# A change to a kernel

A Trainium2 kernel in raw Bass. Each change is traced through the code before it is run; then its result is given, and at the end why.

## The inputs

From the reference program:

~~~python
kernel_name = 'mk_vit_tower_d1_tok_img768_r4_b39f22'
~~~

The reference program's inputs, by name, type and shape:

~~~text
x: float32 [64, 3, 96, 96]
L0_tok_W: float32 [192, 768]
L0_tok_b: float32 [192]
L0_attn_log_slope: float32 [12]
L0_attn_Wq: float32 [192, 192]
L0_attn_Wk: float32 [192, 192]
L0_attn_Wv: float32 [192, 192]
L0_attn_Wo: float32 [192, 192]
L0_attn_Wg1: float32 [192, 16]
L0_attn_Wg2: float32 [16, 192]
L0_attn_ln_w: float32 [192]
L0_attn_ln_b: float32 [192]
L0_ffn_gate_w: float32 [8, 192]
L0_ffn_w13: float32 [8, 1024, 192]
L0_ffn_w2: float32 [8, 192, 512]
L0_ffn_norm_w: float32 [8, 192]
~~~

## The kernel

This version passes the check below. Parts that the changes do not touch are left out, as marked.

~~~python
from contextlib import ExitStack
import numpy as np
import concourse.bass as bass
from concourse import mybir
F32 = mybir.dt.float32
F32R = mybir.dt.float32r
BF16 = mybir.dt.bfloat16
I32 = mybir.dt.int32
ALU = mybir.AluOpType
ACT = mybir.ActivationFunctionType
AX_X = mybir.AxisListType.X
P = 128
# ... lines 13 to 15 left out
NTOK = B_IMG * SEQ
FEAT = PATCH * PATCH * CH_IN
KC = FEAT // P
D = 192
HALF = D // 2
# ... lines 21 to 26 left out
BLK = 2 * SEQ
CB = 4
CHUNK = CB * BLK
NCHUNK = NTOK // CHUNK
TC = 96
NTC = NTOK // TC
CT = CHUNK // TC
PAIRS = 3
E = 8
HID = 512
HC = HID // P
CAP = 720
SP_ = 120
SJ = CAP // SP_
MOV = CAP // 2
ROW = E + D
TAIL = D - P
# ... lines 44 to 54 stand in the diff
NCONST = _at
def constants():
    c = np.zeros((P, NCONST), np.float32)
    p = np.arange(P)
    c[:, _C["ident"]] = np.eye(P)
    c[:, _C["tri"]] = p[:, None] < p[None, :]
    c[:, _C["mask"]] = np.stack([p % 32 < 16, p % 32 >= 16], 1)
    m, n = np.arange(BLK)[:, None], np.arange(BLK)[None, :]
    keep = (n >= m) & (n // SEQ == m // SEQ)
# ... lines 64 to 72 stand in the diff
    c[:, _C["part"]] = p[:, None]
    return c
def build(nc, xT, wT, b, ls, wq, wkg, wv, wg2, wo, lnw, lnb, gwT, w13T, w2T, nwT, const, out):
    table = nc.dram_tensor("table", [NTOK, TROW], F32).ap()
    rows = nc.dram_tensor("rows", [NTOK, D], F32).ap()
    with ExitStack() as ctx:
        def sb(name, shape, dt=F32):
            return ctx.enter_context(nc.sbuf_tensor(name, shape, dt))
        def sem(name):
            return ctx.enter_context(nc.semaphore(name))
        def need(eng, s, value):
            if not (isinstance(value, int) and value <= 0):
                eng.wait_ge(s, value)
# ... lines 86 to 95 left out
        lnw_s = sb("lnw_s", [P, D])
# ... lines 97 to 104 left out
        hold2 = sb("hold2", [P, 2 * NTC * SP_ // 2 + 2 * NTC * E * SJ])
# ... lines 106 to 126 left out
        h2 = sb("h2", [TC, NTC, D])
        y1 = sb("y1", [TC, CT, D])
        y2 = sb("y2", [TC, CT, D])
# ... lines 130 to 139 left out
        ve3 = sb("ve3", [TC, CT])
        rms = sb("rms", [TC, NTC])
        xf = sb("xf", [TC, CT, D])
        xfT = sb("xfT", [HALF, 2, CT, TC])
        lgT = hold2[0:E, NTC * SP_:NTC * SP_ + NTOK]
        zrow = sb("zrow", [TC, NTC, ROW])
        top = sb("top", [TC, NTC])
        ex = sb("ex", [TC, E, NTC])
        probs = sb("probs", [TC, E, NTC])
# ... lines 149 to 165 stand in the diff
        hot_p = hold2[0:TC, 0:2 * NTC * SP_ // 2].bitcast(BF16).rearrange("p (c s) -> p c s", s=SP_)
        at = 2 * NTC * SP_ // 2
        hot_e = hold2[0:TC, at:at + 2 * NTC * E * SJ].bitcast(BF16).rearrange("p (c x s) -> p c x s", x=2, s=E * SJ)
        tok_of = sb("tok_of", [SP_, 2 * E * SJ])
        token = sb("token", [SP_, E * SJ])
        empty = sb("empty", [SP_, E * SJ])
        gather_at = sb("gather_at", [SP_, E * SJ], I32)
        add_at = sb("add_at", [SP_, E * SJ], I32)
        act_h = hold1[:, 0:HC * CAP].rearrange("p (c n) -> p c n", c=HC)
        silu_g = [hold1[:, HC * CAP + s * MOV:HC * CAP + (s + 1) * MOV] for s in range(2)]
# ... lines 176 to 183 left out
        zin = [sb("zin0", [SP_, SJ, TROW]),
               hold3[0:SP_, at:at + SJ * TROW].rearrange("p (j d) -> p j d", j=SJ)]
        zA_hi = sb("zA_hi", [P, CAP], F32R)
        zA_lo = sb("zA_lo", [P, CAP], F32R)
        zB = sb("zB", [P, CAP], F32R)
        wslot = [sb(f"wslot{u}", [SP_, SJ]) for u in range(2)]
        yo = [hold0[0:SP_, u * SJ * D:(u + 1) * SJ * D].rearrange("p (j d) -> p j d", j=SJ) for u in range(2)]
        gi = [sb(f"gi{u}", [SP_, SJ], I32) for u in range(2)]
        si = sb("si", [SP_, SJ], I32)
        bank = [ctx.enter_context(nc.psum_tensor(f"bank{i}", [P, 512], F32)) for i in range(5)]
        trio = ctx.enter_context(nc.psum_tensor("trio", [P, 3, 512], F32))
# ... lines 195 to 199 left out
        ps_l = bank[4]
        ps_d = bank[4]
# ... lines 202 to 229 left out
        ring_taken = sem("ring_taken")
# ... lines 231 to 234 left out
        go_ready = sem("go_ready")
# ... lines 236 to 241 left out
        y1_ready = sem("y1_ready")
        y2_ready = sem("y2_ready")
        h2_ready = sem("h2_ready")
# ... lines 245 to 247 left out
        rstd2_ready = sem("rstd2_ready")
        xf_ready = sem("xf_ready")
        ssq_ready = sem("ssq_ready")
        ve3_ready = sem("ve3_ready")
        rms_ready = sem("rms_ready")
        zn_ready = sem("zn_ready")
        lg_turned = sem("lg_turned")
        ex_ready = sem("ex_ready")
        probs_exp = sem("probs_exp")
# ... lines 257 to 262 stand in the diff
        weights_ready = sem("weights_ready")
        base_ready = sem("base_ready")
        table_out = sem("table_out")
        base_out = sem("base_out")
        we_in = [sem(f"we_in{u}") for u in range(2)]
        w2_in = [sem(f"w2_in{u}") for u in range(2)]
        rows_in = [[sem(f"rows_in{u}{half}") for half in range(2)] for u in range(2)]
        gi_ready = sem("gi_ready")
        si_ready = sem("si_ready")
        w_hi = sem("w_hi")
# ... lines 273 to 276 left out
        wslot_ready = sem("wslot_ready")
        g_done = sem("g_done")
        u_done = sem("u_done")
        silu_ready = sem("silu_ready")
        a_ready = sem("a_ready")
        ffn_done = sem("ffn_done")
        y_ready = sem("y_ready")
        added = sem("added")
        def apart(eng):
# ... lines 286 to 291 stand in the diff
            return cst[0:rows, _C[name]]
        def colt(name):
            return col(name, TC)
        W_LOADS = 13
        FULL = ("v1", "q0", "v2", "q1", "k1", "v3", "k0", "g0", "t0", "v0", "t2", "g1", "lg")
        ITEMS = {0: ("q0", "q1", "k1", "k0", "g0", "v0", "g1"),
                 1: tuple(n for n in FULL if n not in ("t0", "t2", "lg")),
                 NCHUNK: ("v1", "v2", "v3", "t0", "t2", "lg"), NCHUNK + 1: ("t0", "t2", "lg")}
        BEFORE = len(ITEMS[0]) + len(ITEMS[1])
        def ring(s, w, name):
            if isinstance(s, int) and s < 2:
                n = ITEMS[s].index(name) + (len(ITEMS[0]) if s else 0)
                return n, n % 2
            if isinstance(s, int) and s >= NCHUNK:
                n = BEFORE + len(FULL) * (NCHUNK - 2) + ITEMS[s].index(name)
                n += len(ITEMS[NCHUNK]) if s > NCHUNK else 0
                return n, n % 2
            i = FULL.index(name)
            return len(FULL) * (s - 2) + BEFORE + i, (len(FULL) * w + BEFORE + i) % 2
        def items_before(s, w):
            return ring(s, w, ITEMS[s][0] if isinstance(s, int) and s in ITEMS else FULL[0])[0]
        SINCE_K, SINCE_V = 3, 1
        def steps_of(eng, step):
            step(0, 0)
            step(1, 1)
            with eng.Fori(1, NCHUNK // 2) as it:
                step(2 * it, 0)
                step(2 * it + 1, 1)
            step(NCHUNK, 0)
            step(NCHUNK + 1, 1)
        def parts_of(s):
            if not isinstance(s, int):
                return True, True, True
            return s < NCHUNK, 1 <= s <= NCHUNK, s >= 2
        block = ctx.enter_context(nc.Block())
        @block.sync
        def _(sp):
# ... lines 329 to 344 left out
            sp.dma_start(lnw_s[:, :], lnw.partition_broadcast(P)).then_inc(w_in, 16)
# ... lines 346 to 359 left out
            sp.dma_start(h2[:, :, :], rows.rearrange("(t p) d -> p t d", p=TC)).then_inc(rows_back, 16)
            sp.wait_ge(ones_set, 3)
            sp.dma_start(out[NTOK:NTOK + CAP, :].rearrange("(p j) d -> p j d", j=SJ),
# ... lines 363 to 373 left out
            with sp.Fori(0, NCHUNK) as c:
# ... lines 375 to 379 left out
            sp.wait_ge(av_done, CB * NCHUNK)
# ... lines 381 to 385 left out
            sp.dma_start(out[0:NTOK, :].rearrange("(t p) d -> p t d", p=TC), h2[:, :, :]).then_inc(base_out, 16)
# ... lines 387 to 391 left out
        def _(pool):
# ... lines 393 to 412 left out
            with pool.Fori(0, NTC) as t:
                pool.tensor_tensor(h2[:, bass.ds(t, 1), :], h2[:, bass.ds(t, 1), :], lnb_s[0:TC, :].unsqueeze(1),
                                   ALU.add).then_inc(hb_ready, 1)
            pool.wait_ge(hb_ready, NTC)
            def pool_step(s, w):
                project, attend, after = parts_of(s)
                r = s - 2
                if project and after:
                    pool.wait_ge(energy_done, CB * (s - 1))
                    take_chunk(s, w)
# ... lines 423 to 428 stand in the diff
                                       ALU.mult).then_inc(y2_ready, 1)
# ... lines 430 to 435 stand in the diff
                    pool.wait_ge(ve3_ready, r + 1)
# ... lines 437 to 442 stand in the diff
                need(pool, wslot_ready, e - 1)
                pool.tensor_copy(gi[u][:, :], gather_at[:, bass.ds(e * SJ, SJ)]).then_inc(gi_ready, 1)
                index_copied = in_register(pool, e + 1)
                apart(pool)
                pool.wait_ge(gi_ready, index_copied)
                for j in range(SJ):
                    pool.indirect_dma_start(out=zin[u][:, j, :], out_offset=None, in_=table,
                                            in_offset=bass.IndirectOffsetOnAxis(ap=gi[u][:, j:j + 1], axis=0),
                                            bounds_check=NTOK - 1, oob_is_err=True).then_inc(
                                                rows_in[u][j // (SJ // 2)], 16)
            def add_rows(e, u):
# ... lines 454 to 458 left out
                for j in range(SJ):
# ... lines 460 to 462 left out
                    pool.indirect_dma_start(out=out, in_=yo[u][:, j, :], in_offset=None,
                                            out_offset=bass.IndirectOffsetOnAxis(ap=si[:, j:j + 1], axis=0),
                                            bounds_check=NTOK + CAP - 1, oob_is_err=True,
                                            compute_op=ALU.add).then_inc(added, 16)
            pool.wait_ge(table_out, 16 * (2 * NCHUNK + 1))
# ... lines 468 to 484 left out
        def _(act):
            act.wait_ge(c_in, 16)
            act.wait_ge(w_in, 16 * W_LOADS)
            for hh in range(HEADS):
                act.activation(decay[:, hh, :], col("diff", BLK), ACT.Exp,
                               scale=ls_s[:, hh:hh + 1]).then_inc(exp_ready, 1)
            def xnT_out(it):
                for u in range(RING):
                    t = RING * it + u
                    act.wait_ge(xn_turned, t + 1)
                    act.activation(xnT[:, :, bass.ds(t * P, P)],
                                   ps_t[u][0:HALF, 0:2 * P].rearrange("p (f n) -> p f n", f=2),
                                   ACT.Copy).then_inc(xnT_ready, 1)
# ... lines 498 to 500 left out
            def act_step(s, w):
                project, attend, after = parts_of(s)
                r = s - 2
                def item(name):
                    before, at = ring(s, w, name)
                    act.wait_ge(ring_full, before + 1)
                    return ps_ring[at]
                def q_out(f):
                    src = item(f"q{f}")
                    for odd in range(2):
                        ins = act.activation(qm[w][f][:, odd, :], src[0:HALF, 0:CHUNK], ACT.Silu,
                                             scale=cst[0:HALF, _C["mask"].start + odd:_C["mask"].start + odd + 1])
                    ins.then_inc(ring_taken, 1)
                def k_out(f):
                    src = item(f"k{f}")
                    if f:
                        act.activation(g1[w][HALF:HALF + G, :], src[HALF:HALF + G, 0:CHUNK],
                                       ACT.Copy).then_inc(g1_ready, 1)
                    act.activation(kT[w][f][:, :], src[0:HALF, 0:CHUNK], ACT.Silu).then_inc(ring_taken, 1)
                def v_out(i):
                    act.activation(vp[i % 2][:, :, :].rearrange("p j (x d) -> p j x d", d=HD)[:, :, 0:4:3, :],
                                   item(f"v{i}")[0:BLK, 0:D].rearrange("p (j x d) -> p j x d", x=2, d=HD),
                                   ACT.Silu).then_inc(ring_taken, 1)
                def gate_out(f):
                    src = item(f"g{f}")
                    if f == 0 and after:
                        act.wait_ge(go_ready, CB * (s - 1))
                    act.activation(gate[w][:, f, :], src[0:HALF, 0:CHUNK], ACT.Tanh,
                                   scale=0.5).then_inc(ring_taken, 1)
                def turned_out(u0, n):
                    act.activation(xfT[:, :, u0:u0 + n, :],
                                   item(f"t{u0}")[0:HALF, 0:n * 2 * TC].rearrange("p (f u n) -> p f u n", f=2, n=TC),
                                   ACT.Copy).then_inc(ring_taken, 1)
                if attend:
# ... lines 535 to 537 left out
                if attend:
# ... lines 539 to 542 left out
                if attend:
# ... lines 544 to 547 left out
                if after:
# ... lines 549 to 551 left out
                if after:
# ... lines 553 to 555 left out
                if after:
# ... lines 557 to 560 left out
                    act.activation(lgT[:, bass.ds(CHUNK * r, CHUNK)], item("lg")[0:E, 0:CHUNK],
                                   ACT.Copy).then_inc(ring_taken, 1)
                    act.wait_ge(rms_ready, r + 1)
                    for u in range(CT):
                        act.activation(zrow[:, bass.ds(CT * r + u, 1), E:ROW].squeeze(1), xf[:, u, :], ACT.Copy,
                                       scale=rms[:, bass.ds(CT * r + u, 1)]).then_inc(zn_ready, 1)
            act_step(0, 0)
            xnT_out(ROUNDS - 1)
            act_step(1, 1)
            with act.Fori(1, NCHUNK // 2) as it:
                act_step(2 * it, 0)
                act_step(2 * it + 1, 1)
            act_step(NCHUNK, 0)
            act_step(NCHUNK + 1, 1)
            act.wait_ge(ex_ready, 1)
            act.activation(probs[:, :, :], ex[:, :, :], ACT.Exp).then_inc(probs_exp, 1)
            def z_hi_out(e, i):
                act.wait_ge(z_turned, 4 * e + i + 1)
                cols = slice(i // 2 * MOV, (i // 2 + 1) * MOV)
                act.activation((zB if i % 2 else zA_hi)[:, cols], ps_z[i % 2][:, 0:MOV], ACT.Copy).then_inc(z_hi, 1)
            def w_hi_out(e, u, i):
                if i == 0:
                    act.wait_ge(we_in[u], 16 * 3 * (half_of(e, u) + 1))
                    need(act, u_done, 8 * e)
                hi, raw, nw = ((wA_hi, wA, nwA), (wB_hi, wB, nwB))[i]
                act.activation(hi[:, :], raw, ACT.Copy, scale=nw[:, bass.ds(e, 1)]).then_inc(w_hi, 1)
            def silus(e):
                for s in range(2 * HC):
                    act.wait_ge(g_done, 8 * e + s + 1)
                    need(act, a_ready, 8 * e + s - 1)
                    act.activation(silu_g[s % 2], ps_g[s % 2][:, 0:MOV], ACT.Silu).then_inc(silu_ready, 1)
            def weigh(e, u, j):
# ... lines 593 to 596 left out
                act.activation(yo[u][:, j, :], ps_y[j % 2][0:SP_, 0:D], ACT.Copy,
                               scale=wslot[u][:, j:j + 1]).then_inc(y_ready, 1)
            def between(e, u):
                z_hi_out(e + 1, 0)
                z_hi_out(e + 1, 1)
                weigh(e, u, 0)
                weigh(e, u, 1)
                z_hi_out(e + 1, 2)
                z_hi_out(e + 1, 3)
                w_hi_out(e + 1, 1 - u, 0)
                weigh(e, u, 2)
                w_hi_out(e + 1, 1 - u, 1)
                for j in range(3, SJ):
                    weigh(e, u, j)
                silus(e + 1)
            w_hi_out(0, 0, 0)
            w_hi_out(0, 0, 1)
            for i in range(4):
                z_hi_out(0, i)
            silus(0)
            between(0, 0)
            with act.Fori(0, E // 2 - 1) as it:
                between(2 * it + 1, 1)
                between(2 * it + 2, 0)
            for j in range(SJ):
                weigh(E - 1, 1, j)
        @block.vector
        def _(dve):
            dve.wait_ge(w_in, 16 * W_LOADS)
            def norm_round(it):
                for u in range(RING):
                    t = RING * it + u
                    dve.wait_ge(embed_done, t + 1)
                    dve.tensor_tensor(h[:, bass.ds(t, 1), :].squeeze(1), ps_h[u][:, 0:D], b_s[:, :],
                                      ALU.add).then_inc(h_ready, 1)
# ... lines 632 to 638 left out
                dve.tensor_scalar(ve[:, :], mv[:, :, 1], EPS_LN, None, ALU.add).then_inc(ve_ready, 1)
                dve.wait_ge(rstd_ready, it + 1)
                for u in range(RING):
                    t = RING * it + u
                    need(dve, xn_turned, t - RING + 1)
                    dve.tensor_scalar(xn[u][:, :], h[:, bass.ds(t, 1), :].squeeze(1), mv[:, u, 0:1],
                                      rstd[:, u:u + 1], ALU.subtract, ALU.mult).then_inc(xn_ready, 1)
# ... lines 646 to 649 left out
            dve.tensor_tensor(decay[:, :, :], decay[:, :, :],
                              col("keep", BLK).unsqueeze(1).broadcast_to([BLK, HEADS, BLK]),
                              ALU.mult).then_inc(decay_ready, 1)
            dve.tensor_scalar(wo_h[:, :, :], wo_s[:, :, :], 0.5, None, ALU.mult).then_inc(woh_ready, 1)
            dve.wait_ge(decay_ready, 1)
            decay_v = decay[:, :, :].rearrange("p (f j x) n -> p f j (x n)", f=2, j=PAIRS)
            def dve_step(s, w):
                project, attend, after = parts_of(s)
                c, r = s - 1, s - 2
                def mask_out(i):
                    if attend:
# ... lines 661 to 666 stand in the diff
                        if i == 0:
                            dve.wait_ge(ring_taken, items_before(s, w))
                        dve.wait_ge(av_done, CB * c + i + 1)
                        dve.scalar_tensor_tensor(gos[1 - w][:, :, cols], gate[1 - w][:, :, cols], 1.0,
                                                 ps_o[0:HALF, 0:2 * BLK].rearrange("p (f n) -> p f n", f=2),
                                                 ALU.add, ALU.mult).then_inc(go_ready, 1)
                mask_out(0)
                if after:
                    for u in range(CT):
                        t = CT * r + u
                        apart(dve)
                        dve.wait_ge(wo_done, CT * r + max(u + 1, 2))
                        dve.bn_stats(stw[:, u, :], ps_w[u]).then_inc(stw_ready, 1)
                        stats_there = in_register(dve, t + 1)
                        apart(dve)
                        dve.wait_ge(stw_ready, stats_there)
                        dve.bn_aggr(mvw[:, u, :], stw[:, u, :]).then_inc(mvw_ready, 1)
                    dve.wait_ge(mvw_ready, CT * (r + 1))
                    dve.tensor_scalar(vew[:, :], mvw[:, :, 1], EPS_LN, None, ALU.add).then_inc(vew_ready, 1)
                    dve.wait_ge(rstdw_ready, r + 1)
# ... lines 687 to 692 stand in the diff
                    for u in range(CT):
                        t = CT * r + u
                        apart(dve)
                        dve.wait_ge(h2_ready, r + 1)
                        dve.bn_stats(sth[:, u, :], h2[:, bass.ds(t, 1), :].squeeze(1)).then_inc(st2_ready, 1)
                        stats_there = in_register(dve, t + 1)
                        apart(dve)
                        dve.wait_ge(st2_ready, stats_there)
                        dve.bn_aggr(mv2[:, u, :], sth[:, u, :]).then_inc(mv2_ready, 1)
                    dve.wait_ge(mv2_ready, CT * (r + 1))
                    dve.tensor_scalar(ve2[:, :], mv2[:, :, 1], EPS_LN, None, ALU.add).then_inc(ve2_ready, 1)
                gate_mul(1)
                mask_out(2)
                if after:
# ... lines 707 to 709 left out
                    for u in range(CT):
                        dve.tensor_scalar(xf[:, u, :], h2[:, bass.ds(CT * r + u, 1), :].squeeze(1), mv2[:, u, 0:1],
                                          rstd2[:, u:u + 1], ALU.subtract, ALU.mult).then_inc(xf_ready, 1)
                gate_mul(2)
                mask_out(3)
                gate_mul(3)
                if after:
                    dve.wait_ge(ssq_ready, CT * (r + 1))
                    dve.tensor_scalar(ve3[:, :], ssq[:, :], 1.0 / D, EPS_FFN / 4, ALU.mult,
                                      ALU.add).then_inc(ve3_ready, 1)
            steps_of(dve, dve_step)
            links = [0]
            def link(ins):
                links[0] += 1
                ins.then_inc(route_step, 1)
                dve.wait_ge(route_step, links[0])
            def per_expert(a):
                return a.unsqueeze(1).broadcast_to([TC, E, NTC])
            def by_tile(a):
                return a.rearrange("p e t -> p t e")
            def per_tile(name):
                return colt(name).unsqueeze(2).broadcast_to([TC, E, NTC])
            lg = ps_l[0:TC, 0:E * NTC].rearrange("p (t e) -> p e t", e=E)
            dve.wait_ge(lg_turned, 2)
# ... lines 734 to 748 stand in the diff
            link(dve.tensor_tensor(cnt[:, :, :], hot[:, 0, :, :], hot[:, 1, :, :], ALU.add))
            link(dve.tensor_tensor_scan(upto[:, :, :].rearrange("p e t -> p (e t)"), colt("reset"),
                                        cnt[:, :, :].rearrange("p e t -> p (e t)"), 0.0, ALU.mult, ALU.add))
            dve.tensor_tensor(upto[:, :, :], upto[:, :, :], cnt[:, :, :], ALU.subtract).then_inc(counts_ready, 1)
            link(dve.tensor_tensor(top[:, :], best[:, 0, :], best[:, 1, :], ALU.add))
# ... lines 754 to 792 stand in the diff
            link(dve.scalar_tensor_tensor(token[:, :], tile_of, float(TC), part_of, ALU.mult, ALU.add))
            dve.tensor_scalar(gather_at[:, :], token[:, :], -float(TC), 0.0, ALU.add, ALU.max).then_inc(index_ready, 1)
            link(dve.tensor_scalar(empty[:, :], tile_of, 0.0, None, ALU.is_equal))
            link(dve.tensor_tensor(empty[:, :], empty[:, :], col("slot_id", SP_), ALU.mult))
            dve.scalar_tensor_tensor(add_at[:, :], token[:, :], -float(TC), empty[:, :], ALU.add,
                                     ALU.add).then_inc(index_ready, 1)
            link(dve.tensor_tensor(cws[:, :], cw[:, 0, :], cw[:, 1, :], ALU.add))
            link(dve.reciprocal(top[:, :], rms[:, :]))
            link(dve.tensor_tensor(cws[:, :], cws[:, :], top[:, :], ALU.mult))
            def add_base(t):
                dve.scalar_tensor_tensor(h2[:, t, :], zrow[:, t, E:ROW], cws[:, t:t + 1], h2[:, t, :], ALU.mult,
                                         ALU.add).then_inc(base_ready, 1)
            def w_lo_out(e):
                for i, (w, nw, hi, lo) in enumerate(((wA, nwA, wA_hi, wA_lo), (wB, nwB, wB_hi, wB_lo))):
                    n = P if i == 0 else TAIL
                    dve.wait_ge(w_hi, 2 * e + i + 1)
                    dve.scalar_tensor_tensor(lo[0:n, :], w[0:n, :], nw[0:n, bass.ds(e, 1)],
                                             hi[0:n, :].bitcast(F32), ALU.mult, ALU.subtract).then_inc(w_split, 1)
            def z_lo_out(e, u):
                for i in range(4):
                    cols = slice(i // 2 * MOV, (i // 2 + 1) * MOV)
                    dve.wait_ge(z_hi, 4 * e + i + 1)
                    if i % 2:
                        dve.tensor_tensor(zB[TAIL:P, cols], ps_z[1][TAIL:P, 0:MOV],
                                          zB[TAIL:P, cols].bitcast(F32), ALU.subtract).then_inc(z_split, 1)
                    else:
                        dve.tensor_tensor(zA_lo[:, cols], ps_z[0][:, 0:MOV], zA_hi[:, cols].bitcast(F32),
                                          ALU.subtract).then_inc(z_split, 1)
                need(dve, y_ready, SJ * (e - 1))
                dve.tensor_copy(wslot[u][:, :], zin[u][:, :, bass.ds(e, 1)].squeeze(2)).then_inc(wslot_ready, 1)
            def products(e):
                need(dve, ffn_done, SJ * e)
                for s in range(2 * HC):
# ... lines 826 to 828 left out
                    dve.tensor_tensor(act_h[:, m, sh * MOV:(sh + 1) * MOV], silu_g[s % 2], ps_u[s % 2][:, 0:MOV],
                                      ALU.mult).then_inc(a_ready, 1)
# ... lines 831 to 845 left out
        def _(pe):
            ident = col("ident")
            pe.wait_ge(wT_in, 16)
            def embed(it):
                for u in range(RING):
# ... lines 851 to 853 left out
                    for k in range(KC):
                        mm = pe.matmul(ps_h[u][:, 0:D], xt[u][:, k, :], wT_s[:, k, :], start=(k == 0),
                                       stop=(k == KC - 1))
                    mm.then_inc(embed_done, 1)
            def turn_xn(it):
                for u in range(RING):
# ... lines 860 to 862 left out
                    for f in range(2):
                        mm = pe.transpose(ps_t[u][0:HALF, f * P:(f + 1) * P], xn[u][:, f * HALF:(f + 1) * HALF],
                                          ident)
                    mm.then_inc(xn_turned, 1)
            embed(0)
            embed(1)
            pe.wait_ge(c_in, 16)
            turn_xn(0)
            with pe.Fori(2, ROUNDS) as it:
# ... lines 872 to 877 stand in the diff
                before_step = items_before(s, w)
                def item(name):
                    before, at = ring(s, w, name)
                    need(pe, ring_taken, before - 1)
                    return ps_ring[at]
                def proj(name, f, M, weights):
                    out_ = item(name)
                    for k in range(2):
                        mm = pe.matmul(out_[0:M, 0:CHUNK], weights(k), xs[w][:, k, :], start=(k == 0), stop=(k == 1))
                    mm.then_inc(ring_full, 1)
# ... lines 888 to 901 left out
                def values(i):
                    at = xs[w] if i == 0 else xs[1 - w]
                    out_ = item(f"v{i}")
                    for k in range(2):
                        mm = pe.matmul(out_[0:BLK, 0:D], at[:, k, i * BLK:(i + 1) * BLK], wv_s[:, k, :],
                                       start=(k == 0), stop=(k == 1))
                    mm.then_inc(ring_full, 1)
                def logits():
                    out_ = item("lg")
                    pe.wait_ge(ring_taken, ring(s, w, "t2")[0] + 1)
                    for f in range(2):
                        mm = pe.matmul(out_[0:E, 0:CHUNK], gw_s[:, f, :], xfT[:, f, :, :].rearrange("p u n -> p (u n)"),
                                       start=(f == 0), stop=(f == 1))
                    mm.then_inc(ring_full, 1)
                def energy(i):
                    n = CB * c + i
                    if i == 0:
                        pe.wait_ge(ring_taken, before_step - SINCE_K)
                    need(pe, ed_ready, n)
                    cols = slice(i * BLK, (i + 1) * BLK)
                    for f in range(2):
                        for j in range(PAIRS):
                            rows_ = slice(32 * j, 32 * j + 32)
                            mm = pe.matmul(trio[0:BLK, j, f * 2 * BLK:(f + 1) * 2 * BLK], kT[1 - w][f][rows_, cols],
                                           qm[1 - w][f][rows_, :, cols], start=True, stop=True)
                    mm.then_inc(energy_done, 1)
                def attention(i):
                    n = CB * c + i
                    pe.wait_ge(ring_taken, ring(s, w, f"v{i}")[0] + 1 if i else before_step - SINCE_V)
                    pe.wait_ge(ed_ready, n + 1)
                    need(pe, go_ready, n)
                    for f in range(2):
                        for odd in range(2):
                            for j in range(PAIRS):
                                mm = pe.matmul(ps_o[32 * j:32 * j + 32, f * BLK:(f + 1) * BLK],
# ... lines 937 to 939 left out
                    mm.then_inc(av_done, 1)
                def project_out():
                    pe.wait_ge(go_ready, CB * (r + 1))
                    for u in range(CT):
                        for f in range(2):
                            mm = pe.matmul(ps_w[u], gos[w][:, f, u * TC:(u + 1) * TC], wo_h[:, f, :], start=(f == 0),
                                           stop=(f == 1))
                        mm.then_inc(wo_done, 1)
                def turn(u0, n):
                    out_ = item(f"t{u0}")
                    for u in range(u0, u0 + n):
                        pe.wait_ge(xf_ready, CT * r + u + 1)
                        for f in range(2):
                            at = (f * n + u - u0) * TC
                            mm = pe.transpose(out_[0:HALF, at:at + TC], xf[:, u, f * HALF:(f + 1) * HALF],
                                              ident[0:TC, 0:TC])
                    mm.then_inc(ring_full, 1)
                if attend:
# ... lines 958 to 963 stand in the diff
                if attend:
                    attention(0)
                    energy(1)
                    values(2)
                query(1)
                key(1)
                if attend:
                    attention(1)
                    energy(2)
# ... lines 973 to 975 left out
                if attend:
                    attention(2)
                    energy(3)
                if after:
# ... lines 980 to 982 left out
                if after:
                    turn(2, 1)
                gates(1)
                if attend:
                    attention(3)
                if after:
                    logits()
            pe_step(0, 0)
            turn_xn(ROUNDS - 1)
            pe.wait_ge(xnT_ready, NT)
            pe_step(1, 1)
            pe.wait_ge(woh_ready, 1)
            with pe.Fori(1, NCHUNK // 2) as it:
# ... lines 996 to 1008 stand in the diff
            pe.matmul(ps_d[0:TC, 0:E * NTC], colt("tri")[:, 0:TC], cnt[:, :, :].rearrange("p e t -> p (e t)"), start=True,
                      stop=False)
            pe.matmul(ps_d[0:TC, 0:E * NTC], ones[0:TC, 0:TC], upto[:, :, :].rearrange("p e t -> p (e t)"), start=False,
                      stop=True).then_inc(places_done, 1)
# ... lines 1013 to 1018 stand in the diff
            mm.then_inc(tokens_done, 1)
            def turn_rows(e, u, half):
                pe.wait_ge(rows_in[u][half], 16 * (SJ // 2) * (half_of(e, u) + 1))
                for i in (2 * half, 2 * half + 1):
                    need(pe, z_split, 4 * e + i - 1)
                    for x in range(SJ // 2):
                        j = half * (SJ // 2) + x
                        if i % 2:
                            src = zin[u][:, j, E + P:TROW]
                        else:
                            src = zin[u][:, j, E:E + P]
                        mm = pe.transpose(ps_z[i % 2][:, x * SP_:(x + 1) * SP_], src, ident[0:SP_, 0:SP_])
                    mm.then_inc(z_turned, 1)
            def hidden(e):
                pe.wait_ge(w_split, 2 * (e + 1))
                pe.wait_ge(z_split, 4 * (e + 1))
                for s in range(2 * HC):
                    sh, m = s // HC, s % HC
                    need(pe, a_ready, 8 * e + s - 1)
                    cols = slice(sh * MOV, (sh + 1) * MOV)
                    for ps, at, done in ((ps_g, m * P, g_done), (ps_u, HID + m * P, u_done)):
                        rows = slice(at, at + P)
# ... lines 1041 to 1043 left out
                        for i, (w, z) in enumerate(parts):
                            mm = pe.matmul(ps[s % 2][:, 0:MOV], w, z, start=(i == 0), stop=(i == len(parts) - 1))
                        mm.then_inc(done, 1)
            def ffn(e, u, j):
# ... lines 1048 to 1051 left out
                for c in range(HC):
                    mm = pe.matmul(ps_y[j % 2][0:SP_, 0:D], act_h[:, c, j * SP_:(j + 1) * SP_],
                                   w2_s[u][:, c, :], start=(c == 0), stop=(c == HC - 1))
                mm.then_inc(ffn_done, 1)
# ... lines 1056 to 1073 left out
def laid_out(x, W, b, ls, Wq, Wk, Wv, Wo, Wg1, Wg2, lnw, lnb, gate_w, w13, w2, norm_w):
    a = np.asarray
    patches = a(x).reshape(B_IMG, CH_IN, GRID, PATCH, GRID, PATCH).transpose(0, 2, 4, 3, 5, 1).reshape(NT, P, KC, P)
    return {
        "xT": np.ascontiguousarray(patches.transpose(0, 3, 2, 1)).reshape(NT * P, KC * P),
        "wT": np.ascontiguousarray(a(W).T), "b": a(b), "ls": a(ls), "wq": a(Wq),
        "wkg": np.concatenate([a(Wk), a(Wg1)], 1), "wv": a(Wv), "wg2": a(Wg2), "wo": a(Wo), "lnw": a(lnw),
        "lnb": a(lnb), "gwT": np.ascontiguousarray(a(gate_w).T),
        "w13T": np.ascontiguousarray(a(w13).transpose(0, 2, 1)).reshape(E * D, 2 * HID),
        "w2T": np.ascontiguousarray(a(w2).transpose(0, 2, 1)).reshape(E * HID, D),
        "nwT": np.ascontiguousarray(a(norm_w).T), "const": constants(),
    }
def kernel(**inputs):
# ... lines 1087 to 1095 left out
    args.append(nc.dram_tensor("out", (NTOK + CAP, D), F32, kind="ExternalOutput").ap())
# ... lines 1097 to 1099 left out
~~~

## The check

Each version is built for the chip and then run in the instruction-level simulator with its race detector on. The run must end, and the outputs must be finite and agree with the reference within bounds. A version can fail by a data race, a semaphore race, a deadlock, NaN or inf, wrong values, a read of memory that it has not written, or a refusal by the build. The simulator fills memory that was never written with NaN and refuses most reads of bytes that still belong to an earlier tile. The race detector takes semaphore waits and drains, with what follows from them, as order. Queue order serves between TensorE's matmuls and transposes, except in the row-tile case below; on another engine it does not order a compute instruction's write after an earlier compute instruction's read, whatever the distance. It also counts as data races, when nothing orders them, two engines on one PSUM bank and 32-partition quadrant, reads included; two matmuls from different row tiles of one tiling mode into one bank and quadrant; and two Pool instructions in which different Q7 cores both read or both write the same 16 partitions, the cores being counted from each operand's start partition. A wait on an engine's compute instruction covers its earlier compute instructions. Most reads of SBUF or PSUM bytes last written under another tensor's name are refused, padding included.

## Change 1, to the kernel above

~~~diff
--- before.py
+++ after.py
@@ -44,11 +44,11 @@
 TROW = ROW + TAIL
 EPS_LN = 1e-5
 EPS_FFN = 1e-6
-FAR = 1000.0
+FAR = 1e6
 _C = {}
 _at = 0
 for _name, _n in (("ident", P), ("tri", P), ("mask", 2), ("diff", BLK), ("keep", BLK), ("slot_p", SP_),
-                  ("slot_ej", E * SJ), ("slot_id", E * SJ), ("expert", E), ("rank", E), ("reset", E * NTC),
+                  ("slot_at", E * SJ), ("slot_id", E * SJ), ("rank", E), ("reset", E * NTC),
                   ("tile1", NTC), ("part", 1)):
     _C[_name] = slice(_at, _at + _n)
     _at += _n
@@ -64,9 +64,8 @@
     c[:BLK, _C["diff"]] = (n - m) * keep
     c[:BLK, _C["keep"]] = keep
     c[:, _C["slot_p"]] = np.arange(SP_)
-    c[:, _C["slot_ej"]] = np.arange(E * SJ)
+    c[:, _C["slot_at"]] = SP_ * np.arange(E * SJ) - E * CAP
     c[:, _C["slot_id"]] = NTOK + TC + p[:, None] + SP_ * (np.arange(E * SJ) % SJ)[None, :]
-    c[:, _C["expert"]] = np.arange(E)
     c[:, _C["rank"]] = E - np.arange(E)
     c[:, _C["reset"]] = (np.arange(E * NTC) % NTC) > 0
     c[:, _C["tile1"]] = np.arange(NTC) + 1
@@ -149,17 +148,16 @@
         left = sb("left", [TC, E, NTC])
         same = sb("same", [TC, E, NTC])
         best = sb("best", [TC, 2, NTC])
-        rank = sb("rank", [TC, NTC])
+        total = sb("total", [TC, NTC])
+        rank = sb("rank", [TC, 2, NTC])
         hot = sb("hot", [TC, 2, E, NTC])
         cnt = sb("cnt", [TC, E, NTC])
         upto = sb("upto", [TC, E, NTC])
         pick = sb("pick", [TC, 2, E, NTC])
         pos = sb("pos", [TC, 2, NTC])
-        exp_of = sb("exp_of", [TC, 2, NTC])
         kept = sb("kept", [TC, 2, NTC])
         cw = sb("cw", [TC, 2, NTC])
         cws = sb("cws", [TC, NTC])
-        jj = sb("jj", [TC, 2, NTC])
         pl = sb("pl", [TC, 2, NTC])
         ej = sb("ej", [TC, 2, NTC])
         far = sb("far", [TC, 2, NTC])
@@ -257,6 +255,8 @@
         route_step = sem("route_step")
         counts_ready = sem("counts_ready")
         places_done = sem("places_done")
+        place_ready = sem("place_ready")
+        hot_p_made = sem("hot_p_made")
         hots_ready = sem("hots_ready")
         tokens_done = sem("tokens_done")
         index_ready = sem("index_ready")
@@ -286,6 +286,12 @@
             eng.wait_ge(c_in, 16)
         def in_register(eng, value):
             return value if isinstance(value, int) else eng.to_reg(value)
+        BY_POOL = NTC // 3
+        def one_hot_places(eng, c0, c1):
+            return eng.tensor_tensor(hot_p[:, c0:c1, :],
+                                     colt("slot_p").unsqueeze(1).broadcast_to([TC, c1 - c0, SP_]),
+                                     pl[:, :, :].rearrange("p k t -> p (k t)")[:, c0:c1].unsqueeze(2)
+                                     .broadcast_to([TC, c1 - c0, SP_]), ALU.is_equal)
         def half_of(e, u):
             return (e - u) // 2
         def col(name, rows=P):
@@ -423,6 +429,7 @@
                 if after:
                     pool.wait_ge(vew_ready, r + 1)
                     pool.tensor_tensor(rstdw[:, :], vew[:, :], mhalf[0:TC, :], ALU.pow).then_inc(rstdw_ready, 1)
+                if after and attend:
                     pool.wait_ge(y1_ready, CT * (r + 1))
                     pool.tensor_tensor(y2[:, :, :], y1[:, :, :],
                                        lnw_s[0:TC, :].unsqueeze(1).broadcast_to([TC, CT, D]),
@@ -430,6 +437,7 @@
                     pool.wait_ge(y2_ready, r + 1)
                     mine = bass.ds(CT * r, CT)
                     pool.tensor_tensor(h2[:, mine, :], h2[:, mine, :], y2[:, :, :], ALU.add).then_inc(h2_ready, 1)
+                if after:
                     pool.wait_ge(ve2_ready, r + 1)
                     pool.tensor_tensor(rstd2[:, :], ve2[:, :], mhalf[0:TC, :], ALU.pow).then_inc(rstd2_ready, 1)
                 if after:
@@ -437,6 +445,9 @@
                     pool.tensor_tensor(rms[:, bass.ds(CT * r, CT)], ve3[:, :], mhalf[0:TC, :],
                                        ALU.pow).then_inc(rms_ready, 1)
             steps_of(pool, pool_step)
+            pool.wait_ge(place_ready, 1)
+            one_hot_places(pool, 0, NTC).then_inc(hot_p_made, 1)
+            one_hot_places(pool, NTC, NTC + BY_POOL).then_inc(hot_p_made, 1)
             pool.wait_ge(index_ready, 2)
             def gather(e, u):
                 need(pool, z_turned, 4 * (e - 1))
@@ -661,6 +672,14 @@
                         dve.wait_ge(energy_done, CB * c + i + 1)
                         dve.tensor_tensor(ed, trio[0:BLK, :, 0:4 * BLK].rearrange("p j (f n) -> p f j n", f=2),
                                           decay_v, ALU.mult).then_inc(ed_ready, 1)
+                def residual():
+                    dve.wait_ge(y1_ready, CT * (r + 1))
+                    dve.tensor_tensor(y2[:, :, :], y1[:, :, :],
+                                      lnw_s[0:TC, :].unsqueeze(1).broadcast_to([TC, CT, D]),
+                                      ALU.mult).then_inc(y2_ready, 1)
+                    dve.wait_ge(y2_ready, r + 1)
+                    mine = slice(CT * r, CT * (r + 1))
+                    dve.tensor_tensor(h2[:, mine, :], h2[:, mine, :], y2[:, :, :], ALU.add).then_inc(h2_ready, 1)
                 def gate_mul(i):
                     if attend:
                         cols = slice(i * BLK, (i + 1) * BLK)
@@ -687,6 +706,8 @@
                     for u in range(CT):
                         dve.tensor_scalar(y1[:, u, :], ps_w[u], mvw[:, u, 0:1], rstdw[:, u:u + 1],
                                           ALU.subtract, ALU.mult).then_inc(y1_ready, 1)
+                    if not attend:
+                        residual()
                 gate_mul(0)
                 mask_out(1)
                 if after:
@@ -734,15 +755,15 @@
             link(dve.tensor_reduce(top[:, :], by_tile(lg), AX_X, ALU.max))
             dve.tensor_tensor(ex[:, :, :], lg, per_expert(top[:, :]), ALU.subtract).then_inc(ex_ready, 1)
             dve.wait_ge(probs_exp, 1)
-            link(dve.tensor_reduce(rank[:, :], by_tile(probs[:, :, :]), AX_X, ALU.add))
-            link(dve.reciprocal(top[:, :], rank[:, :]))
+            link(dve.tensor_reduce(total[:, :], by_tile(probs[:, :, :]), AX_X, ALU.add))
+            link(dve.reciprocal(top[:, :], total[:, :]))
             link(dve.tensor_tensor(left[:, :, :], probs[:, :, :], per_expert(top[:, :]), ALU.mult))
             for k in range(2):
                 link(dve.tensor_reduce(best[:, k, :], by_tile(left[:, :, :]), AX_X, ALU.max))
                 link(dve.tensor_tensor(same[:, :, :], left[:, :, :], per_expert(best[:, k, :]), ALU.is_equal))
                 link(dve.tensor_tensor(cnt[:, :, :], same[:, :, :], per_tile("rank"), ALU.mult))
-                link(dve.tensor_reduce(rank[:, :], by_tile(cnt[:, :, :]), AX_X, ALU.max))
-                link(dve.tensor_tensor(hot[:, k, :, :], cnt[:, :, :], per_expert(rank[:, :]), ALU.is_equal))
+                link(dve.tensor_reduce(rank[:, k, :], by_tile(cnt[:, :, :]), AX_X, ALU.max))
+                link(dve.tensor_tensor(hot[:, k, :, :], cnt[:, :, :], per_expert(rank[:, k, :]), ALU.is_equal))
                 if k == 0:
                     link(dve.scalar_tensor_tensor(left[:, :, :], hot[:, 0, :, :], -4.0, left[:, :, :], ALU.mult,
                                                   ALU.add))
@@ -754,39 +775,33 @@
             link(dve.reciprocal(cws[:, :], top[:, :]))
             link(dve.tensor_tensor(cw[:, :, :], best[:, :, :], cws[:, :].unsqueeze(1).broadcast_to([TC, 2, NTC]),
                                    ALU.mult))
-            for k in range(2):
-                link(dve.tensor_tensor(pick[:, k, :, :], hot[:, k, :, :], per_tile("expert"), ALU.mult))
-                link(dve.tensor_reduce(exp_of[:, k, :], by_tile(pick[:, k, :, :]), AX_X, ALU.add))
             dve.wait_ge(places_done, 1)
-            for k in range(2):
-                link(dve.tensor_tensor(pick[:, k, :, :], hot[:, k, :, :],
-                                       ps_d[0:TC, 0:E * NTC].rearrange("p (e t) -> p e t", e=E), ALU.mult))
-                link(dve.tensor_reduce(pos[:, k, :], by_tile(pick[:, k, :, :]), AX_X, ALU.add))
-            link(dve.tensor_scalar(kept[:, :, :], pos[:, :, :], float(CAP), None, ALU.is_lt))
-            link(dve.tensor_scalar(jj[:, :, :], pos[:, :, :], float(SP_), None, ALU.is_ge))
-            for i in range(2, SJ):
-                link(dve.scalar_tensor_tensor(jj[:, :, :], pos[:, :, :], float(i * SP_), jj[:, :, :], ALU.is_ge,
-                                              ALU.add))
-            link(dve.scalar_tensor_tensor(pl[:, :, :], jj[:, :, :], -float(SP_), pos[:, :, :], ALU.mult, ALU.add))
-            link(dve.scalar_tensor_tensor(ej[:, :, :], exp_of[:, :, :], float(SJ), jj[:, :, :], ALU.mult, ALU.add))
-            link(dve.tensor_scalar(far[:, :, :], kept[:, :, :], -FAR, FAR, ALU.mult, ALU.add))
+            link(dve.tensor_tensor(pick[:, :, :, :], hot[:, :, :, :],
+                                   ps_d[0:TC, 0:E * NTC].rearrange("p (e t) -> p e t", e=E).unsqueeze(1)
+                                   .broadcast_to([TC, 2, E, NTC]), ALU.mult))
+            link(dve.tensor_reduce(pos[:, :, :], pick[:, :, :, :].rearrange("p k e t -> p k t e"), AX_X, ALU.add))
+            dve.tensor_scalar(pl[:, :, :], pos[:, :, :], float(SP_), None, ALU.mod).then_inc(place_ready, 1)
+            dve.tensor_scalar(far[:, :, :], pos[:, :, :], float(CAP), FAR, ALU.is_ge,
+                              ALU.mult).then_inc(place_ready, 1)
+            link(dve.scalar_tensor_tensor(ej[:, :, :], rank[:, :, :], -float(CAP), pos[:, :, :], ALU.mult, ALU.add))
+            link(dve.tensor_tensor(ej[:, :, :], ej[:, :, :], pl[:, :, :], ALU.subtract))
             link(dve.tensor_tensor(ej[:, :, :], ej[:, :, :], far[:, :, :], ALU.add))
             for k in range(2):
                 mine = slice(k * NTC, (k + 1) * NTC)
                 link(dve.tensor_tensor(hot_e[:, mine, 1, :],
-                                       colt("slot_ej").unsqueeze(1).broadcast_to([TC, NTC, E * SJ]),
+                                       colt("slot_at").unsqueeze(1).broadcast_to([TC, NTC, E * SJ]),
                                        ej[:, k, :].unsqueeze(2).broadcast_to([TC, NTC, E * SJ]), ALU.is_equal))
                 link(dve.tensor_scalar(hot_e[:, mine, 0, :], hot_e[:, mine, 1, :], colt("part"), None, ALU.mult))
-                link(dve.tensor_tensor(hot_e[:, mine, 1, :], hot_e[:, mine, 1, :],
-                                       colt("tile1").unsqueeze(2).broadcast_to([TC, NTC, E * SJ]), ALU.mult))
-                dve.tensor_tensor(hot_p[:, mine, :], colt("slot_p").unsqueeze(1).broadcast_to([TC, NTC, SP_]),
-                                  pl[:, k, :].unsqueeze(2).broadcast_to([TC, NTC, SP_]),
-                                  ALU.is_equal).then_inc(hots_ready, 1)
+                dve.tensor_tensor(hot_e[:, mine, 1, :], hot_e[:, mine, 1, :],
+                                  colt("tile1").unsqueeze(2).broadcast_to([TC, NTC, E * SJ]),
+                                  ALU.mult).then_inc(hots_ready, 1)
+            link(dve.tensor_scalar(kept[:, :, :], pos[:, :, :], float(CAP), None, ALU.is_lt))
             link(dve.tensor_tensor(cw[:, :, :], cw[:, :, :], kept[:, :, :], ALU.mult))
-            for k in range(2):
-                link(dve.tensor_tensor(pick[:, k, :, :], hot[:, k, :, :], per_expert(cw[:, k, :]), ALU.mult))
+            link(dve.tensor_tensor(pick[:, :, :, :], hot[:, :, :, :],
+                                   cw[:, :, :].unsqueeze(2).broadcast_to([TC, 2, E, NTC]), ALU.mult))
             dve.tensor_tensor(zrow[:, :, 0:E].rearrange("p t e -> p e t"), pick[:, 0, :, :], pick[:, 1, :, :],
                               ALU.add).then_inc(weights_ready, 1)
+            one_hot_places(dve, NTC + BY_POOL, 2 * NTC).then_inc(hots_ready, 1)
             dve.wait_ge(tokens_done, 1)
             link(dve.tensor_copy(tok_of[:, :], ps_s[0:SP_, 0:2 * E * SJ]))
             part_of, tile_of = tok_of[:, 0:E * SJ], tok_of[:, E * SJ:2 * E * SJ]
@@ -872,6 +887,11 @@
                 embed(it)
                 turn_xn(it - 1)
             pe.wait_ge(w_in, 16 * W_LOADS)
+            def turn_logits(r0, r1):
+                pe.wait_ge(ring_taken, ring(r1 + 1, (r1 + 1) % 2, "lg")[0] + 1)
+                for t in range(CT * r0, CT * r1):
+                    mm = pe.transpose(ps_l[0:TC, t * E:(t + 1) * E], lgT[:, t * TC:(t + 1) * TC], ident[0:E, 0:E])
+                mm.then_inc(lg_turned, 1)
             def pe_step(s, w):
                 project, attend, after = parts_of(s)
                 c, r = s - 1, s - 2
@@ -958,6 +978,9 @@
                     energy(0)
                 if after:
                     project_out()
+                if after and not attend:
+                    pe.wait_ge(go_ready, CB * NCHUNK)
+                    turn_logits(0, NCHUNK - 1)
                 if attend:
                     values(1)
                 query(0)
@@ -996,13 +1019,6 @@
                 pe_step(2 * it, 0)
                 pe_step(2 * it + 1, 1)
             pe_step(NCHUNK, 0)
-            def turn_logits(r0, r1):
-                pe.wait_ge(ring_taken, ring(r1 + 1, (r1 + 1) % 2, "lg")[0] + 1)
-                for t in range(CT * r0, CT * r1):
-                    mm = pe.transpose(ps_l[0:TC, t * E:(t + 1) * E], lgT[:, t * TC:(t + 1) * TC], ident[0:E, 0:E])
-                mm.then_inc(lg_turned, 1)
-            pe.wait_ge(go_ready, CB * NCHUNK)
-            turn_logits(0, NCHUNK - 1)
             pe_step(NCHUNK + 1, 1)
             turn_logits(NCHUNK - 1, NCHUNK)
             pe.wait_ge(counts_ready, 1)
@@ -1013,6 +1029,9 @@
             for i in range(2 * NTC):
                 if i % NTC == 0:
                     pe.wait_ge(hots_ready, i // NTC + 1)
+                    pe.wait_ge(hot_p_made, i // NTC + 1)
+                if i == NTC + BY_POOL:
+                    pe.wait_ge(hots_ready, 3)
                 mm = pe.matmul(ps_s[0:SP_, 0:2 * E * SJ], hot_p[:, i, :],
                                hot_e[:, i, :, :].rearrange("p x s -> p (x s)"), start=(i == 0),
                                stop=(i == 2 * NTC - 1))
~~~

### Trace

1. Hunks in order.
 - Constants: `FAR` becomes 1e6, `slot_ej` becomes `slot_at`, `expert` goes.
 - SBUF: `total` is added and `rank` gains a k dimension. `exp_of` and `jj` go.
 - Semaphores `place_ready` and `hot_p_made` are added, with the helper `one_hot_places`.
 - Pool: in the last step the y2 and h2 work leaves Pool. After the steps, Pool writes two pieces of `hot_p`.
 - Vector: `residual()` is added in the last step.
 - Routing: position arithmetic is rewritten with `ALU.mod`, and `pick` is handled in one instruction for both k.
 - PE: `turn_logits(0, NCHUNK - 1)` moves into the last step after `project_out()`, and new waits guard the token matmuls.

2. Does the new slot arithmetic name the same slot? CAP=720, SP_=120, SJ=6 and E=8, so `slot_at[x]` = 120x - 5760. The `rank` constant is 8-e, and the masked maximum gives 8-e for the chosen expert. Then `ej` = -720(8-e) + pos - pos mod 120 = 720e - 5760 + 120·floor(pos/120). With x = 6e+j this is 120x - 5760, an exact match.
 - First: e=0, pos=0 gives -5760, so x=0. Middle: e=3, pos=250 gives -5760+2160+240=-3360, so x=20=3·6+2. Last: e=7, pos=719 gives -720+600=-120, so x=47.
 - For pos=720 or more, `far` adds 1e6. No `slot_at` exceeds -120, so the row is all zero. All values are integers well under 2^24, so fp32 equality holds.

3. Is each read in the rewritten chain ordered? `pl` and `far` are issued without `link`. The next instruction, `ej` from `rank` and `pos`, is linked, and its wait covers the earlier Vector instructions. The subtraction of `pl` and the addition of `far` come after that. `pos` is linked before its three readers. `rank[:, k, :]` and `total` are linked writes. `pick` is rewritten with `cw` only after the linked reduce has read it. This closes.

4. Operand shapes. `pick`, `hot` and the `ps_d` broadcast have free dims (2, E, NTC), three in number. `decay_v` and `ed` already run with three free dims, and the Trainium skill's DVE page on scalar operands names the tensor_tensor layout as three 3-D patterns. Only one tensor input is PSUM. The reduce reads "p k t e" over X into [TC,2,NTC]. `ALU.mod` on Vector with a constant 120 is new; the Trainium skill does not say whether it is supported, so a residual risk stays.

5. `hot_p` on Pool: may Pool touch the bytes when it does? It is `hold2` columns 0 to NTC·120, while `lgT` starts at column NTC·120, so they are disjoint and share one tensor name. `pool.wait_ge(place_ready, 1)` follows the `pl` instruction, which follows Vector's `wait_ge(places_done, 1)`. Former Vector writes of `hot_p` were ordered by the same wait, so earlier users are as far behind as before. `far` raises the same semaphore to 2 later on the same engine, so 1 stands for `pl`. `cst` reaches Pool through Vector's own c_in wait in `apart(dve)`. `pl` is never rewritten.
 - Both Pool instructions start every operand at partition 0, so each Q7 core stays on its own 16 partitions. No PSUM operand is involved.

6. Coverage of the 2·NTC columns: Pool writes 0..NTC, then NTC..NTC+BY_POOL; Vector writes NTC+BY_POOL..2·NTC. PE at i=0 waits `hots_ready` 1 and `hot_p_made` 1. At i=NTC it waits 2 and 2. At i=NTC+BY_POOL it waits `hots_ready` 3, the increment on Vector's piece. Each `hots_ready` increment from the k loop now sits on the final `tile1` multiply, after linked writes of both hot_e halves. Can it stall? Vector reaches its third increment without waiting on Pool or PE after `places_done`, and Pool needs only `place_ready`. No cycle.

7. The moved residual, s=NCHUNK+1, r=NCHUNK-1. Vector overwrites `y2`, which Pool last read at r=NCHUNK-2. Vector waited `h2_ready` to NCHUNK-1 in the preceding step, and that increment is on Pool's reading add. Pool's lnb additions to `h2` lie behind it too. `lnw_s` is covered by Vector's opening `w_in` wait.
 - Within Vector: `y1_ready` CT·NCHUNK, then `y2_ready` NCHUNK, then `h2_ready` NCHUNK before `bn_stats`. Pool skips exactly those instructions, so neither count doubles. Pool's last `y2_ready` wait is for NCHUNK-1 and precedes the Vector increment through `h2_ready`; no alternative increment can meet it.
 - Does removing Pool's `y1_ready` wait lose an order? Pool next waits `ve2_ready`, raised later by Vector.

8. `turn_logits` after `project_out()`. It waits `ring_taken` for step NCHUNK's "lg", which ACT copies before entering the last step, so PE's last step is not needed. `go_ready` CB·NCHUNK was already met inside `project_out`. In Fori bodies attend is True, so the branch fires only once.
 - Is bank 4 free while Vector reads `ps_w`? The lines naming `ps_o`, `ps_w` and the ring banks are left out. The printed use argues for separation: in steady state `attention(0)` writes `ps_o` right after `project_out`, without waiting for `ps_w` reads, so `ps_w` and `ps_o` cannot share a bank. The `go_ready` wait before `ps_l` writes fits bank 4 being `ps_o`'s. Under the old order, a `ps_w` there could have overwritten the turned logits with the later projection, unless columns differed. Attention does not run in the last step, so `ps_o` has no new writer. The bank assignment remains an inference.

9. Space: scratch changes by NTC + NTC - 2·NTC - 2·NTC, a shrink of 2·NTC words, and the constant row loses 8 columns. Two semaphores are added; the hidden list is not countable, but this is small.

10. Weighing: no printed line leaves a race, stall or value error. The riskiest new accesses are Pool's writes to `hot_p`, closed by `pool.wait_ge(place_ready, 1)` and `pe.wait_ge(hot_p_made, i // NTC + 1)`, and the bank-4 transposes beside `ps_w` reads, whose banks are unseen. `ALU.mod` legality is the other remaining doubt. The forecast is a pass.

Verdict before the run: it passes the check (chance of passing: 79 in 100).

### Result

The version was refused by the build.

~~~text
AssertionError: tensor_tensor on nc.gpsimd: is_equal with in0 dt.float32, in1 dt.float32 and out dt.bfloat16 has no Pool-engine datapath: with a floating-point out the Pool engine runs only pow, or add, subtract and mult on floating-point inputs (neuron-cc: NCC_IBIR766 "the Pool engine only supports pow/add/subtract/mult for float TensorTensor", or NCC_IXCG966 / NCC_IXCG083 when in0 is a 32- or 64-bit integer); use nc.vector.tensor_tensor
  line 1116, in kernel: build(nc, *args)
  line 397, in build: @block.gpsimd
  line 449, in _: one_hot_places(pool, 0, NTC).then_inc(hot_p_made, 1)
  line 291, in one_hot_places: return eng.tensor_tensor(hot_p[:, c0:c1, :],
~~~

## Trying a fix

The build stops at `one_hot_places(pool, 0, NTC)`: the helper issues `tensor_tensor` with `ALU.is_equal`, both inputs fp32, and writes `hot_p`, a BF16 view of `hold2`. With a floating-point output Pool's `tensor_tensor` runs only pow, or add, subtract and mult on floating-point inputs. Trace step 5 checked the bytes, order and cores, not the operation. Change 1 brought this in by giving Pool the comparison that Vector ran before. The second Pool call, for columns NTC to NTC + BY_POOL, has the same slip; the other printed Pool `tensor_tensor` calls use pow, mult and add. One repair is to use an engine that can run this `tensor_tensor` comparison. Vector ran these operands before the change, so it takes all 2·NTC columns through the helper. `BY_POOL`, `place_ready` and the third `hots_ready` wait then have no use.

~~~diff
--- before.py
+++ after.py
@@ -256,5 +256,4 @@
         counts_ready = sem("counts_ready")
         places_done = sem("places_done")
-        place_ready = sem("place_ready")
         hot_p_made = sem("hot_p_made")
         hots_ready = sem("hots_ready")
@@ -287,5 +286,4 @@
         def in_register(eng, value):
             return value if isinstance(value, int) else eng.to_reg(value)
-        BY_POOL = NTC // 3
         def one_hot_places(eng, c0, c1):
             return eng.tensor_tensor(hot_p[:, c0:c1, :],
@@ -446,7 +444,4 @@
                                        ALU.pow).then_inc(rms_ready, 1)
             steps_of(pool, pool_step)
-            pool.wait_ge(place_ready, 1)
-            one_hot_places(pool, 0, NTC).then_inc(hot_p_made, 1)
-            one_hot_places(pool, NTC, NTC + BY_POOL).then_inc(hot_p_made, 1)
             pool.wait_ge(index_ready, 2)
             def gather(e, u):
@@ -781,7 +776,6 @@
                                    .broadcast_to([TC, 2, E, NTC]), ALU.mult))
             link(dve.tensor_reduce(pos[:, :, :], pick[:, :, :, :].rearrange("p k e t -> p k t e"), AX_X, ALU.add))
-            dve.tensor_scalar(pl[:, :, :], pos[:, :, :], float(SP_), None, ALU.mod).then_inc(place_ready, 1)
-            dve.tensor_scalar(far[:, :, :], pos[:, :, :], float(CAP), FAR, ALU.is_ge,
-                              ALU.mult).then_inc(place_ready, 1)
+            link(dve.tensor_scalar(pl[:, :, :], pos[:, :, :], float(SP_), None, ALU.mod))
+            link(dve.tensor_scalar(far[:, :, :], pos[:, :, :], float(CAP), FAR, ALU.is_ge, ALU.mult))
             link(dve.scalar_tensor_tensor(ej[:, :, :], rank[:, :, :], -float(CAP), pos[:, :, :], ALU.mult, ALU.add))
             link(dve.tensor_tensor(ej[:, :, :], ej[:, :, :], pl[:, :, :], ALU.subtract))
@@ -796,4 +790,5 @@
                                   colt("tile1").unsqueeze(2).broadcast_to([TC, NTC, E * SJ]),
                                   ALU.mult).then_inc(hots_ready, 1)
+                one_hot_places(dve, k * NTC, (k + 1) * NTC).then_inc(hot_p_made, 1)
             link(dve.tensor_scalar(kept[:, :, :], pos[:, :, :], float(CAP), None, ALU.is_lt))
             link(dve.tensor_tensor(cw[:, :, :], cw[:, :, :], kept[:, :, :], ALU.mult))
@@ -802,5 +797,4 @@
             dve.tensor_tensor(zrow[:, :, 0:E].rearrange("p t e -> p e t"), pick[:, 0, :, :], pick[:, 1, :, :],
                               ALU.add).then_inc(weights_ready, 1)
-            one_hot_places(dve, NTC + BY_POOL, 2 * NTC).then_inc(hots_ready, 1)
             dve.wait_ge(tokens_done, 1)
             link(dve.tensor_copy(tok_of[:, :], ps_s[0:SP_, 0:2 * E * SJ]))
@@ -1031,6 +1025,4 @@
                     pe.wait_ge(hots_ready, i // NTC + 1)
                     pe.wait_ge(hot_p_made, i // NTC + 1)
-                if i == NTC + BY_POOL:
-                    pe.wait_ge(hots_ready, 3)
                 mm = pe.matmul(ps_s[0:SP_, 0:2 * E * SJ], hot_p[:, i, :],
                                hot_e[:, i, :, :].rearrange("p x s -> p (x s)"), start=(i == 0),
~~~

Pool no longer issues a comparison. For each k Vector writes NTC columns of `hot_p` and raises `hot_p_made` once, so TensorE's waits for 1 and 2 still match, and the linked `pl` is ordered before its readers. No new wait can form a cycle. The remaining risk lies in code the refusal hid: the Vector block had not been built, so `ALU.mod` there is untried, and the bank beside the moved transposes rests on left-out lines. A pass is likelier than not. Chance of passing: 73 in 100.

The patched version was refused by the build.

~~~text
DOES NOT COMPILE: (TensorScalarPtr: I-2056)Source Kernel "kernel:"File "kernel.py",line 778 [INTERNAL_ERROR] [NCC_IXCG864] ISA check failed
 6# 0x000055A9B4B3A59B in bin/walrus_driver
[cut]
~~~

### A second try, on top of the first

The first fault is gone: the kernel builds past Pool's block, and the compiler's ISA check now refuses one Vector instruction that it hid. The message names TensorScalarPtr I-2056 at line 778 and NCC_IXCG864; its stack is cut. In the diff's numbering `pl` with `ALU.mod` stands on line 783, and the first try removed five lines above it, so line 778 is that instruction. Change 1 set this off by replacing the `jj` comparisons with mod; steps 4 and 10 of the trace named the doubt, and no other printed line uses mod. A repair must supply pos - 120·floor(pos/120) from accepted operations. The former chain counts how many of 120, 240, 360, 480 and 600 `pos` reaches; built in `pl` itself it needs no `jj`, and the new `ej` arithmetic stays.

~~~diff
--- before.py
+++ after.py
@@ -776,5 +776,9 @@
                                    .broadcast_to([TC, 2, E, NTC]), ALU.mult))
             link(dve.tensor_reduce(pos[:, :, :], pick[:, :, :, :].rearrange("p k e t -> p k t e"), AX_X, ALU.add))
-            link(dve.tensor_scalar(pl[:, :, :], pos[:, :, :], float(SP_), None, ALU.mod))
+            link(dve.tensor_scalar(pl[:, :, :], pos[:, :, :], float(SP_), None, ALU.is_ge))
+            for i in range(2, SJ):
+                link(dve.scalar_tensor_tensor(pl[:, :, :], pos[:, :, :], float(i * SP_), pl[:, :, :], ALU.is_ge,
+                                              ALU.add))
+            link(dve.scalar_tensor_tensor(pl[:, :, :], pl[:, :, :], -float(SP_), pos[:, :, :], ALU.mult, ALU.add))
             link(dve.tensor_scalar(far[:, :, :], pos[:, :, :], float(CAP), FAR, ALU.is_ge, ALU.mult))
             link(dve.scalar_tensor_tensor(ej[:, :, :], rank[:, :, :], -float(CAP), pos[:, :, :], ALU.mult, ALU.add))
~~~

Each instruction of the new chain has a form that the passing kernel ran, and each is linked before the next reads `pl`. For `pos` below 720 the result equals the remainder: 250 counts 2 and leaves 10. From 720 on the count stays 5, but `far` still empties the `hot_e` row. No tile or semaphore is added. What remains is a fault after this check, such as `far` pairing is_ge with mult, or the bank beside the moved transposes. Chance of passing: 82 in 100.

The patched version passed the check.

The pass confirms both causes: with `hot_p` on Vector and mod replaced, the build accepts the kernel and the check holds; the patched version was not run on a chip. The patch cures both faults. It gives up Pool's share of `hot_p`, so that split is gone, and linking `far` adds a wait that the next linked `ej` instruction would have covered.

## Why change 1 failed

Two operations lacked support on the engine that was to run them. By the build's message, Pool's `tensor_tensor` with a floating-point output has no comparison; before the change Vector issued it. The second rule comes from the compiler's ISA check: Vector's `tensor_scalar` with `ALU.mod` is refused, and replacing that one line was enough to pass. That message names a line and not the operation; the first instruction put in its place has the same output, input and scalar, with `ALU.is_ge` for `ALU.mod`, and it was accepted. The former `jj` comparisons had kept mod out.

On a chip. The build refuses this version, so no program exists and nothing reaches a chip.

The trace in hindsight. Step 5 went wrong. It asked "may Pool touch the bytes when it does?" and answered with columns, waits, Q7 cores and the absence of PSUM. It did not ask whether Pool can run the operation. Step 10 then named the right instructions as riskiest but closed them with waits, which say nothing about the datapath.

The printed code showed the change of engine: `one_hot_places(eng, c0, c1)` takes an engine, ends in `ALU.is_equal`, and is called with `pool`, while Pool's other printed `tensor_tensor` calls use only `ALU.pow`, `ALU.mult` and `ALU.add`. That pattern should have raised the question.

The doubt in steps 4 and 10 about `ALU.mod` on Vector was right: the second run refused that instruction. It was weighed as a residual risk and the forecast stayed a pass, although the kernel already had a comparison chain that gave the same number for every `pos` below 720.

Two details were also wrong, without effect on the result. Step 3 gives `pos` three readers, but change 1 has four: `pl`, `far`, `ej` and `kept`, all after the link. Step 8 puts `attention(0)` right after `project_out`, but `values(1)` and `query(0)` are issued between them; the printed wait of `values(1)` is on `ring_taken`, not on reads of `ps_w`, and the lines that define `query` are left out.

The slot arithmetic of step 2 and the space count of step 9 recount correctly, and the patched version keeps the new `ej` arithmetic.

To carry over. When a change moves an elementwise instruction from Vector to Pool, or brings in an operation that the kernel has not used on that engine, check the operation together with its input and output dtypes against what the engine runs, as well as ordering and memory: by these messages a float-output `tensor_tensor` on Pool may use pow, or add, subtract and mult on floating-point inputs, and `is_equal` is refused; Vector's `tensor_scalar` with `ALU.mod` was refused as well.
